# Embedding lookups, pairwise dot-product interactions and a three-layer network

A Trainium2 kernel in raw Bass, and a series of changes to it. Each change is traced through the code, then its result is given.

The kernel looks up 27 embedding rows for each of 512 samples, forms all pairwise dot products, joins them with dense inputs and applies a three-layer network. Tables in `FOUND` are loaded whole; DVE and ACT write one-hot `marks`, and the PE multiplies them with the table split into `high` and `low` (the first half of job 0 with `raw` itself), while GPSIMD gathers the remaining rows and the PE transposes them. PE, DVE and ACT all walk `STEPS`, the list in `ORDER`, and `ring_at` shares PSUM banks among the steps. `PACE` holds chosen gathers back until a semaphore reaches a value. Every dependency between engines is a counted semaphore such as `low_ready`, `marked`, `marks_used`, `taken` or `products`.

## The inputs

The reference program's inputs, by name, type and shape:

~~~text
dense_ctx: float32 [512, 16]
ids: int32 [512, 27]
tbl_0: float32 [1250, 128]
tbl_1: float32 [1000, 128]
tbl_2: float32 [1000, 128]
tbl_3: float32 [1250, 128]
tbl_4: float32 [12500, 128]
tbl_5: float32 [12500, 128]
tbl_6: float32 [1250, 128]
tbl_7: float32 [125000, 128]
tbl_8: float32 [1000, 128]
tbl_9: float32 [12500, 128]
tbl_10: float32 [1250, 128]
tbl_11: float32 [1250, 128]
tbl_12: float32 [1000, 128]
tbl_13: float32 [1250, 128]
tbl_14: float32 [12500, 128]
tbl_15: float32 [1000, 128]
tbl_16: float32 [12500, 128]
tbl_17: float32 [1000, 128]
tbl_18: float32 [1000, 128]
tbl_19: float32 [1250, 128]
tbl_20: float32 [1250, 128]
tbl_21: float32 [12500, 128]
tbl_22: float32 [1000, 128]
tbl_23: float32 [1000, 128]
tbl_24: float32 [1250, 128]
tbl_25: float32 [1000, 128]
tbl_26: float32 [12500, 128]
W_top1: float32 [367, 512]
b_top1: float32 [512]
W_top2: float32 [512, 256]
b_top2: float32 [256]
W_top3: float32 [256, 1]
~~~

## The kernel

This version passes the check below.

~~~python
from contextlib import ExitStack
import concourse.bass as bass
from concourse import mybir
F32 = mybir.dt.float32
F32R = mybir.dt.float32r
I32 = mybir.dt.int32
ALU = mybir.AluOpType
ACT = mybir.ActivationFunctionType
B, F, D = 512, 27, 128
DENSE, H1, H2 = 16, 512, 256
P = 128
STRIP = 32
BANK = 512
M1, M2 = H1 // P, H2 // P
TILES = [(b, P) for b in range(0, B, P)]
TP = 125
TP_EVEN = TP // 16 * 16
FOUND = [(1, 0, 8), (2, 0, 8), (8, 0, 8), (12, 0, 8), (15, 0, 8), (17, 0, 8), (18, 0, 8), (22, 0, 8), (23, 0,
         8), (25, 0, 8), (0, 128, 10), (3, 128, 10)]
JOBS = [(s0, B - s0) for _, s0, _ in FOUND]
CHUNKS = [c for _, _, c in FOUND]
MOST = max(CHUNKS)
NEEDED = [len([1 for s0, _ in JOBS if s0 <= b0]) for b0, _ in TILES]
MARK_SIZE = 1024
def chunks(n):
    return 1 << (MARK_SIZE // n).bit_length() - 1
UNITS = [(j, c, c + chunks(n)) for j, (_, n) in enumerate(JOBS) for c in range(0, CHUNKS[j], chunks(n))]
def units_of(j):
    return [u for u in UNITS if u[0] == j]
HALF = [units_of(j)[(len(units_of(j)) + 1) // 2][1] for j in range(len(JOBS))]
def chunks_in(j, h):
    return (0, HALF[j]) if h == 0 else (HALF[j], CHUNKS[j])
def units_in(j, h):
    return [u for u in units_of(j) if (u[1] >= HALF[j]) == bool(h)]
BY_ACT = [u for u in UNITS if u[0] >= 1 and u[2] == CHUNKS[u[0]]]
BY_DVE = [u for u in UNITS if u not in BY_ACT]
MB = 8
MARK_BUFS, RAW_BUFS, SPLIT_BUFS, ROW_BUFS = MB, 3, 3, 2
IDS_BANKS, AWAY_BUFS = 3, 2
def through(units, j):
    return len([u for u in units if u[0] <= j])
def lows(j):
    return j + 1
PLACES = [f for f in range(F) if f not in [x for x, _, _ in FOUND]] + [f for f, _, _ in FOUND[::-1]]
def place_of(j):
    return F - 1 - j
N_GATHERED = [F - n for n in NEEDED]
SLOTS = max(N_GATHERED)
AT_ID = [sum(N_GATHERED[:i]) for i in range(len(TILES))]
PER_BANK = BANK // P
F_PITCH = -(-F // PER_BANK) * PER_BANK
GROUPS = [[range(g, min(g + PER_BANK, ng)) for g in range(0, ng, PER_BANK)] for ng in N_GATHERED]
RING_BANKS = 3
K_STEPS = (F - 1) // 2
PAIRS = F * K_STEPS
BLOCKS = -(-(PAIRS + DENSE) // P)
PAIRS_IN = [min(P, PAIRS - c * P) for c in range(BLOCKS)]
K_IN = [min(P, PAIRS + DENSE - c * P) for c in range(BLOCKS)]
DENSE_AT = PAIRS_IN[-1]
EARLY = P // K_STEPS + 1
MIDDLE = 2 * P // K_STEPS + 1
WARM_FIRST = 5
WARM_SECOND = 0
GRAM_PARTS = 4
ORDER = """
find 0 0, find 0 1, find 1 0, find 1 1, turn 0 0, find 2 0, find 2 1, find 3 0, find 3 1, find 4 0
turn 0 1, find 4 1, turn 0 2, find 5 0, turn 0 3, find 5 1, turn 0 4, find 6 0, find 6 1, find 7 0
find 7 1, turn 1 0, find 8 0, find 8 1, find 9 0, turn 1 1, find 9 1, find 10 0, turn 1 2, turn 1 3
find 10 1, gram 0 0, gram 0 1, find 11 0, gram 0 2, gram 0 3, find 11 1, turn 2 0, turn 2 1, gram 1 0
gram 1 1, gram 1 2, pairs 0 0, pairs 0 1, turn 2 2, pairs 0 2, gram 1 3, turn 2 3, l1 0 0, l1 0 1
l1 0 2, l1 0 3, l1 0 4, gram 2 0, gram 2 1, gram 2 2, pairs 1 0, turn 3 0, pairs 1 1, pairs 1 2
l2 0 0, l2 0 1, gram 2 3, l3 0, l1 1 0, turn 3 1, l1 1 1, l1 1 2, l1 1 3, l1 1 4, l2 1 0, pairs 2 0
l2 1 1, pairs 2 1, pairs 2 2, turn 3 2, l3 1, l1 2 0, turn 3 3, l1 2 1, gram 3 0, gram 3 1, l1 2 2
l1 2 3, l1 2 4, gram 3 2, gram 3 3, l2 2 0, l2 2 1, pairs 3 0, pairs 3 1, l3 2, pairs 3 2, l1 3 0
l1 3 1, l1 3 2, l1 3 3, l1 3 4, l2 3 0, l2 3 1, l3 3
"""
def steps():
    words = [w.split() for w in ORDER.replace("\n", ",").split(",") if w.strip()]
    return [(kind, *(int(n) for n in at)) for kind, *at in words]
STEPS = steps()
PACE = """
8 marks_used 1, 10 marks_used 3, 12 marks_used 6, 14 marks_used 8, 16 marks_used 10, 18 marks_used 13
20 marks_used 15, 22 marks_used 18, 24 marks_used 20, 26 turned 4, 28 marks_used 25, 30 marks_used 27
32 marks_used 30, 34 turned 6, 36 marks_used 35, 38 marks_used 38, 40 turned 9, 42 gram_part 2
44 gram_part 3, 46 marks_used 50, 48 gram_part 5, 50 products 2, 52 l1_done 1, 54 gram_part 7, 56 paired 6
58 products 3, 60 l1_done 7
"""
def paces():
    rows = [w.split() for w in PACE.replace("\n", ",").split(",") if w.strip()]
    return {int(gather): (of, int(value)) for gather, of, value in rows}
def takes(step):
    kind, i, *part = step
    if kind == "find":
        return [(kind, i)] if part[0] == 0 else []
    if kind in ("l1", "l2"):
        return [(kind, i, m) for m in range(M1 if kind == "l1" else M2)] if part[0] == 0 else []
    return [] if kind == "gram" else [step]
RING = [use for s in STEPS for use in takes(s)]
MOVED = [s for s in STEPS if s[0] == "turn" or s[0] == "find" and s[2] == 1]
TURNS = [s for s in STEPS if s[0] == "turn"]
def in_ring(moved):
    return RING.index(moved[:2] if moved[0] == "find" else moved)
LAST_OF = [max(e for e, s in enumerate(MOVED)
               if (s[1] <= i if s[0] == "turn" else JOBS[s[1]][0] <= TILES[i][0])) for i in range(len(TILES))]
FIRST_RING = max(in_ring(s) for s in MOVED[:LAST_OF[0] + 1]) + 1
LAST_OF[0] = max(e for e, s in enumerate(MOVED) if in_ring(s) < FIRST_RING)
LATE_RING = len([use for s in STEPS[:STEPS.index(("find", len(JOBS) - 1, 1))] for use in takes(s)])
def ring_at(use):
    e = RING.index(use)
    if e >= LATE_RING:
        at = (e - LATE_RING) % (IDS_BANKS + RING_BANKS)
        return RING_BANKS + 2 + at if at < IDS_BANKS else at - IDS_BANKS
    return e % (RING_BANKS + 2 if e < FIRST_RING else RING_BANKS)
def marks_order():
    made, used, before = 0, 0, []
    for s in STEPS:
        n = min(len(UNITS), used + MARK_BUFS)
        before.append(UNITS[made:n])
        made = max(made, n)
        if s[0] == "find":
            used += len(units_in(s[1], s[2]))
    return before
def build(nc, ids, found_ids, tables, w1, w2, small, denseT, out):
    ctx = ExitStack()
    with ctx:
        def sb(name, shape, dt=F32):
            return ctx.enter_context(nc.sbuf_tensor(name, shape, dt))
        def pb(name, shape):
            return ctx.enter_context(nc.psum_tensor(name, shape, F32))
        def sem(name):
            return ctx.enter_context(nc.semaphore(name))
        ids_sb = sb("ids_sb", [P, sum(N_GATHERED)], I32)
        rows = sb("rows", [P, ROW_BUFS, SLOTS, D])
        rowsT = sb("rowsT", [P, B, F_PITCH])
        rowsT_f = rowsT[:, :, :].rearrange("p b f -> p f b")
        raw = sb("raw", [TP, RAW_BUFS, MOST * D])
        high = sb("high", [TP, SPLIT_BUFS, MOST * D], F32R)
        low = sb("low", [TP, SPLIT_BUFS, MOST * D], F32R)
        fids = sb("fids", [len(FOUND), B], I32)
        fids_r = sb("fids_r", [P, B], F32R)
        pick = sb("pick", [P, len(FOUND)], F32R)
        row_no_i = {c: sb(f"row_no_i{c}", [P, c], I32) for c in sorted(set(CHUNKS))}
        row_no = {c: sb(f"row_no{c}", [P, c]) for c in sorted(set(CHUNKS))}
        away = sb("away", [TP, AWAY_BUFS, MARK_SIZE])
        marks = sb("marks", [TP, MARK_BUFS, MARK_SIZE], F32R)
        gram = sb("gram", [P, F + K_STEPS, STRIP])
        pairs = sb("pairs", [P, F, K_STEPS])
        pairs_flat = pairs[:, :, :].rearrange("p a k -> p (a k)")
        zT = sb("zT", [P, BLOCKS, B])
        w1_sb = sb("w1_sb", [P, BLOCKS, H1])
        w2_sb = sb("w2_sb", [P, M1, H2])
        small_sb = sb("small_sb", [P, M1 + M2 + M2])
        b1_sb, b2_sb, w3_sb = small_sb[:, 0:M1], small_sb[:, M1:M1 + M2], small_sb[:, M1 + M2:]
        h1T = sb("h1T", [P, M1, P])
        h2T = sb("h2T", [P, M2, P])
        y_sb = sb("y_sb", [1, B])
        ident = sb("ident", [P, P])
        still = sb("still", [P, P])
        ring = pb("ring", [P, RING_BANKS, BANK])
        ids_ps = pb("ids_ps", [P, IDS_BANKS, BANK])
        gram_ps = pb("gram_ps", [P, STRIP, STRIP])
        ids_in = sem("ids_in")
        fids_in = sem("fids_in")
        first_half_in = [sem(f"first_half_in{h}") for h in range(2)]
        raw_in = [sem(f"raw_in{r}") for r in range(RAW_BUFS)]
        w1_in = sem("w1_in")
        w2_in = sem("w2_in")
        small_in = sem("small_in")
        dense_in = sem("dense_in")
        still_ready = sem("still_ready")
        ident_zero = sem("ident_zero")
        ident_ready = sem("ident_ready")
        row_no_made = sem("row_no_made")
        row_no_ready = sem("row_no_ready")
        gram_cleared = sem("gram_cleared")
        pick_ready = sem("pick_ready")
        fids_cleared = sem("fids_cleared")
        fids_ready = sem("fids_ready")
        row_in = [[sem(f"row_in{r}_{s}") for s in range(SLOTS)] for r in range(ROW_BUFS)]
        high_ready = sem("high_ready")
        low_ready = sem("low_ready")
        spread = sem("spread")
        first_marked = sem("first_marked")
        marked = sem("marked")
        marked_too = sem("marked_too")
        away_ready = sem("away_ready")
        marks_used = sem("marks_used")
        turned = sem("turned")
        taken = sem("taken")
        products = sem("products")
        gram_part = sem("gram_part")
        regrouped = sem("regrouped")
        repeated = sem("repeated")
        early_ready = sem("early_ready")
        middle_ready = sem("middle_ready")
        late_ready = sem("late_ready")
        paired = sem("paired")
        z_ready = sem("z_ready")
        z_ready_too = sem("z_ready_too")
        l1_done = sem("l1_done")
        h1_ready = sem("h1_ready")
        l2_done = sem("l2_done")
        h2_ready = sem("h2_ready")
        h2_ready_too = sem("h2_ready_too")
        l3_done = sem("l3_done")
        y_ready = sem("y_ready")
        out_done = sem("out_done")
        def ring_bank(use):
            at = ring_at(use)
            if at < RING_BANKS:
                return ring[:, at, :]
            if at >= RING_BANKS + 2:
                return ids_ps[:, at - RING_BANKS - 2, :]
            at = (at - RING_BANKS) * STRIP // 2
            return gram_ps[:, at:at + STRIP // 2, :].rearrange("p g j -> p (g j)")
        def mark_of(unit, c):
            n = JOBS[unit[0]][1]
            return marks[:, UNITS.index(unit) % MARK_BUFS, (c - unit[1]) * n:(c - unit[1] + 1) * n]
        def marks_of(unit):
            j, c0, c1 = unit
            return marks[:, UNITS.index(unit) % MARK_BUFS, 0:(c1 - c0) * JOBS[j][1]].rearrange(
                "p (c b) -> p c b", c=c1 - c0)
        def window(n, a0, a1):
            flat = gram[0:n, :, :].rearrange("p j i -> p (j i)")
            start = flat[:, (a0 + 1) * STRIP + a0:]
            return bass.AP(start.tensor, start.offset,
                           [list(start.ap[0]), [STRIP + 1, a1 - a0], [STRIP, K_STEPS]])
        block = ctx.enter_context(nc.Block())
        @block.sync
        def _(sp):
            sp.dma_start(ids_sb[:, :], ids).then_inc(ids_in, 16)
            for k, (f, _, c) in enumerate(FOUND):
                if k >= RAW_BUFS:
                    sp.wait_ge(low_ready, lows(k - RAW_BUFS))
                    if k == RAW_BUFS:
                        sp.wait_ge(marks_used, len(units_in(0, 0)))
                whole = tables[f].rearrange("(p r) d -> p (r d)", r=c)
                if k == 0:
                    for h in range(2):
                        d0, d1 = (x * D for x in chunks_in(k, h))
                        for p0, p1 in ((0, TP_EVEN), (TP_EVEN, TP)):
                            sp.dma_start(raw[p0:p1, k, d0:d1], whole[p0:p1, d0:d1]).then_inc(first_half_in[h], 16)
                else:
                    for p0, p1 in ((0, TP_EVEN), (TP_EVEN, TP)):
                        sp.dma_start(raw[p0:p1, k % RAW_BUFS, 0:c * D],
                                     whole[p0:p1, :]).then_inc(raw_in[k % RAW_BUFS], 16)
                if k == 1:
                    sp.dma_start(small_sb[:, :], small).then_inc(small_in, 16)
                if k == 4:
                    sp.dma_start(zT[DENSE_AT:DENSE_AT + DENSE, BLOCKS - 1, :], denseT).then_inc(dense_in, 16)
                if 4 <= k < 4 + BLOCKS:
                    c = k - 4
                    whole_16 = K_IN[c] // 16 * 16
                    for p0, p1 in ((0, whole_16), (whole_16, K_IN[c])):
                        if p1 > p0:
                            sp.dma_start(w1_sb[p0:p1, c, :], w1[c * P + p0:c * P + p1, :]).then_inc(w1_in, 16)
                if k == 4 + BLOCKS:
                    sp.dma_start(w2_sb[:, :, :], w2.rearrange("(m p) n -> p m n", p=P)).then_inc(w2_in, 16)
            sp.wait_ge(y_ready, len(TILES))
            sp.dma_start(out, y_sb[:, :]).then_inc(out_done, 16)
            sp.wait_ge(out_done, 16)
        @block.gpsimd
        def _(pool):
            nc.gpsimd.memset(still[:, :], 0.0).then_inc(still_ready, 1)
            nc.gpsimd.memset(ident[:, :], 0.0).then_inc(ident_zero, 1)
            pool.wait_ge(ident_zero, 1)
            nc.gpsimd.affine_select(out=ident[:, :], in_=ident[:, :], compare_op=ALU.not_equal, fill=1.0,
                                    base=0, pattern=[[-1, P]], channel_multiplier=1).then_inc(ident_ready, 1)
            for c in row_no_i:
                nc.gpsimd.iota(row_no_i[c][:, :], pattern=[[1, c]], base=0,
                               channel_multiplier=c).then_inc(row_no_made, 1)
            for i, (_, n) in enumerate(TILES):
                if i == 0:
                    pool.wait_ge(ids_in, 16)
                for s in range(N_GATHERED[i]):
                    if i >= ROW_BUFS and s % PER_BANK == 0:
                        pool.wait_ge(turned, TURNS.index(("turn", i - ROW_BUFS, s // PER_BANK)) + 1)
                    of, value = paces().get(AT_ID[i] + s, ("", 0))
                    if of == "marks_used":
                        pool.wait_ge(marks_used, value)
                    if of == "turned":
                        pool.wait_ge(turned, value)
                    if of == "l1_done":
                        pool.wait_ge(l1_done, value)
                    if of == "paired":
                        pool.wait_ge(paired, value)
                    if of == "gram_part":
                        pool.wait_ge(gram_part, value)
                    if of == "products":
                        pool.wait_ge(products, value)
                    nc.gpsimd.indirect_dma_start(
                        out=rows[0:n, i % ROW_BUFS, s, :], out_offset=None, in_=tables[PLACES[s]],
                        in_offset=bass.IndirectOffsetOnAxis(ap=ids_sb[0:n, AT_ID[i] + s:AT_ID[i] + s + 1], axis=0),
                    ).then_inc(row_in[i % ROW_BUFS][s], 16)
        @block.tensor
        def _(pe):
            def use_ring(use):
                at = RING.index(use)
                held = [x for x in RING[:at] if ring_at(x) == ring_at(use)]
                if held:
                    kind, i, *part = held[-1]
                    if kind == "pairs":
                        wait_z(i, part[0])
                    elif kind == "l1":
                        pe.wait_ge(h1_ready, M1 * i + part[0] + 1)
                    elif kind == "l2":
                        wait_h2(i, part[0])
                    elif kind == "l3":
                        pe.wait_ge(y_ready, i + 1)
                    else:
                        pe.wait_ge(taken, MOVED.index(("find", i, 1) if kind == "find" else held[-1]) + 1)
                return ring_bank(use)
            def wait_z(i, c):
                if c == 1:
                    pe.wait_ge(z_ready_too, i + 1)
                else:
                    pe.wait_ge(z_ready, 2 * i + c // 2 + 1)
            def wait_h2(i, m):
                pe.wait_ge(h2_ready_too if m else h2_ready, i + 1)
            def spread_ids(j):
                b0, n = JOBS[j]
                if j >= IDS_BANKS:
                    pe.wait_ge(marked, through(BY_DVE, j - IDS_BANKS))
                if j - IDS_BANKS >= 1:
                    pe.wait_ge(away_ready, j - IDS_BANKS)
                nc.tensor.matmul(ids_ps[:, j % IDS_BANKS, 0:n], pick[:, j:j + 1].to_broadcast([P, P]), fids_r[:, b0:b0 + n],
                                 start=True, stop=True).then_inc(spread, 1)
            def warm(times, bank):
                for _ in range(times):
                    nc.tensor.matmul(bank[:, 0:P], still[:, :], still[:, :], start=True, stop=True)
            pe.wait_ge(still_ready, 1)
            warm(WARM_FIRST, ring[:, 0, :])
            pe.wait_ge(fids_ready, 1)
            pe.wait_ge(pick_ready, 1)
            for j in range(IDS_BANKS):
                spread_ids(j)
            warm(WARM_SECOND, ring[:, 0, :])
            pe.wait_ge(ident_ready, 1)
            pe.wait_ge(gram_cleared, 1)
            for step in STEPS:
                kind, i = step[:2]
                if kind == "find":
                    _, n = JOBS[i]
                    half = step[2]
                    bank = use_ring(("find", i)) if half == 0 else ring_bank(("find", i))
                    if (i, half) == (0, 0):
                        pe.wait_ge(first_half_in[0], 32)
                    else:
                        pe.wait_ge(low_ready, lows(i))
                    for unit in units_in(i, half):
                        _, c0, c1 = unit
                        if c1 == CHUNKS[i] and i + IDS_BANKS < len(JOBS):
                            spread_ids(i + IDS_BANKS)
                        if unit in BY_ACT:
                            pe.wait_ge(marked_too, BY_ACT.index(unit) + 1)
                        elif unit == UNITS[0]:
                            pe.wait_ge(first_marked, 1)
                        else:
                            pe.wait_ge(marked, BY_DVE.index(unit) + 1)
                        for c in range(c0, c1):
                            if unit == UNITS[0] and c == c0 + 1:
                                pe.wait_ge(marked, 1)
                            if (i, half) == (0, 0):
                                last = nc.tensor.matmul(bank[:, 0:n], raw[:, 0, c * D:(c + 1) * D],
                                                        mark_of(unit, c).bitcast(F32), start=c == 0, stop=False)
                                continue
                            for part in (high, low):
                                last = nc.tensor.matmul(
                                    bank[:, 0:n], part[:, i % SPLIT_BUFS, c * D:(c + 1) * D], mark_of(unit, c),
                                    start=c == 0 and part is high, stop=c == CHUNKS[i] - 1 and part is low)
                        last.then_inc(marks_used, 1)
                elif kind == "turn":
                    n = TILES[i][1]
                    bank = use_ring(step)
                    for m, s in enumerate(GROUPS[i][step[2]]):
                        pe.wait_ge(row_in[i % ROW_BUFS][s], 16 * (i // ROW_BUFS + 1))
                        last = nc.tensor.transpose(bank[:, m * n:(m + 1) * n],
                                                   rows[0:n, i % ROW_BUFS, s, :], ident[0:n, 0:n])
                    last.then_inc(turned, 1)
                elif kind == "gram":
                    b0, n = TILES[i]
                    part = step[2]
                    if part == 0:
                        pe.wait_ge(taken, LAST_OF[i] + 1)
                        if i >= 1:
                            pe.wait_ge(regrouped, 2 * i)
                    for g in range(part * STRIP // GRAM_PARTS, (part + 1) * STRIP // GRAM_PARTS):
                        for s in range(n // STRIP):
                            places = rowsT[:, b0 + s * STRIP + g, 0:F]
                            last = nc.tensor.matmul(gram_ps[s * STRIP:s * STRIP + F, g, 0:F], places, places,
                                                    start=True, stop=True)
                    last.then_inc(products if part == GRAM_PARTS - 1 else gram_part, 1)
                elif kind == "pairs":
                    n = TILES[i][1]
                    bank = use_ring(step)
                    c = step[2]
                    if c == 0:
                        pe.wait_ge(early_ready, i + 1)
                    elif c == 1:
                        pe.wait_ge(middle_ready, i + 1)
                    else:
                        pe.wait_ge(late_ready, i + 1)
                    nc.tensor.transpose(bank[0:PAIRS_IN[c], 0:n], pairs_flat[0:n, c * P:c * P + PAIRS_IN[c]],
                                        ident[0:n, 0:n]).then_inc(paired, 1)
                elif kind == "l1":
                    b0, n = TILES[i]
                    part = step[2]
                    if part == 0:
                        if i == 0:
                            pe.wait_ge(w1_in, 16 * (BLOCKS + 1))
                            pe.wait_ge(dense_in, 16)
                        banks = [use_ring(use) for use in takes(step)]
                        wait_z(i, 0)
                        for m in range(M1):
                            nc.tensor.matmul(banks[m][:, 0:n], w1_sb[0:K_IN[0], 0, m * P:(m + 1) * P],
                                             zT[0:K_IN[0], 0, b0:b0 + n], start=True, stop=False)
                    else:
                        m = part - 1
                        for c in range(1, BLOCKS):
                            if m == 0:
                                wait_z(i, c)
                            last = nc.tensor.matmul(ring_bank(("l1", i, m))[:, 0:n],
                                                    w1_sb[0:K_IN[c], c, m * P:(m + 1) * P],
                                                    zT[0:K_IN[c], c, b0:b0 + n],
                                                    start=False, stop=c == BLOCKS - 1)
                        last.then_inc(l1_done, 1)
                elif kind == "l2":
                    n = TILES[i][1]
                    half = step[2]
                    if i == 0 and half == 0:
                        pe.wait_ge(w2_in, 16)
                    if half == 0:
                        banks = [use_ring(use) for use in takes(step)]
                    else:
                        banks = [ring_bank(("l2", i, m)) for m in range(M2)]
                    for c in range(half * M1 // 2, (half + 1) * M1 // 2):
                        pe.wait_ge(h1_ready, M1 * i + c + 1)
                        for m in range(M2):
                            last = nc.tensor.matmul(banks[m][:, 0:n], w2_sb[:, c, m * P:(m + 1) * P],
                                                    h1T[:, c, 0:n], start=c == 0, stop=c == M1 - 1)
                            if c == M1 - 1:
                                last.then_inc(l2_done, 1)
                elif kind == "l3":
                    n = TILES[i][1]
                    bank = use_ring(step)
                    for c in range(M2):
                        wait_h2(i, c)
                        last = nc.tensor.matmul(bank[0:1, 0:n], w3_sb[:, c:c + 1], h2T[:, c, 0:n],
                                                start=c == 0, stop=c == M2 - 1)
                    last.then_inc(l3_done, 1)
        @block.vector
        def _(dve):
            nc.vector.memset(gram_ps[:, :, :], 0.0).then_inc(gram_cleared, 1)
            nc.vector.memset(fids_r[:, :].bitcast(F32), 0.0).then_inc(fids_cleared, 1)
            dve.wait_ge(ident_ready, 1)
            nc.vector.tensor_copy(pick[:, :], ident[:, 0:len(FOUND)]).then_inc(pick_ready, 1)
            dve.wait_ge(fids_cleared, 1)
            dve.wait_ge(fids_in, 16)
            nc.vector.tensor_copy(fids_r[0:len(FOUND), :], fids[:, :]).then_inc(fids_ready, 1)
            dve.wait_ge(row_no_made, len(row_no))
            for c in row_no:
                nc.vector.tensor_copy(row_no[c][:, :], row_no_i[c][:, :]).then_inc(row_no_ready, 1)
            dve.wait_ge(row_no_ready, len(row_no))
            def subtract(j):
                dve.wait_ge(high_ready, j + 1)
                d0, d1 = (HALF[0] if j == 0 else 0) * D, CHUNKS[j] * D
                nc.vector.tensor_tensor(low[:, j % SPLIT_BUFS, d0:d1], raw[:, j % RAW_BUFS, d0:d1],
                                        high[:, j % SPLIT_BUFS, d0:d1].bitcast(F32),
                                        ALU.subtract).then_inc(low_ready, 1)
            def mark(unit):
                j, c0, c1 = unit
                n = JOBS[j][1]
                u = UNITS.index(unit)
                if c0 == 0:
                    dve.wait_ge(spread, j + 1)
                    if j >= 1:
                        dve.wait_ge(away_ready, j)
                if u >= MARK_BUFS:
                    dve.wait_ge(marks_used, u - MARK_BUFS + 1)
                if u == 0:
                    nc.vector.tensor_tensor(mark_of(unit, 0), ids_ps[0:TP, 0, 0:n],
                                            row_no[CHUNKS[j]][0:TP, 0:1].to_broadcast([TP, n]),
                                            ALU.is_equal).then_inc(first_marked, 1)
                    c0 = 1
                which = row_no[CHUNKS[j]][0:TP, c0:c1].rearrange("p (c o) -> p c o", o=1)
                index = ids_ps[0:TP, j % IDS_BANKS, 0:n].rearrange("p (o b) -> p o b", o=1)
                nc.vector.tensor_tensor(marks_of(unit)[:, c0 - c1:, :], index.to_broadcast([TP, c1 - c0, n]),
                                        which.to_broadcast([TP, c1 - c0, n]), ALU.is_equal).then_inc(marked, 1)
                if u != 0 and c0 == (HALF[0] if j == 0 else 0):
                    subtract(j)
            for step, units in zip(STEPS, marks_order()):
                kind, i, *more = step
                for unit in units:
                    if unit in BY_DVE:
                        mark(unit)
                if kind == "gram" and more[0] == GRAM_PARTS - 1:
                    n = TILES[i][1]
                    dve.wait_ge(products, i + 1)
                    if i >= 1:
                        dve.wait_ge(late_ready, i)
                        dve.wait_ge(paired, BLOCKS * i)
                    for j0, j1 in ((0, K_STEPS), (K_STEPS, F)):
                        nc.vector.transpose(gram[0:n, j0:j1, :], gram_ps[0:n, :, j0:j1].rearrange("p s j -> p j s"),
                                            ).then_inc(regrouped, 1)
                    dve.wait_ge(regrouped, 2 * i + 2)
                    nc.vector.tensor_copy(pairs[0:n, 0:EARLY, :], window(n, 0, EARLY)).then_inc(early_ready, 1)
                    dve.wait_ge(repeated, i + 1)
                    nc.vector.tensor_copy(pairs[0:n, EARLY:MIDDLE, :],
                                          window(n, EARLY, MIDDLE)).then_inc(middle_ready, 1)
                elif kind == "pairs":
                    b0, n = TILES[i]
                    c = more[0]
                    if c != 1:
                        dve.wait_ge(paired, BLOCKS * i + c + 1)
                        nc.vector.tensor_copy(zT[0:PAIRS_IN[c], c, b0:b0 + n],
                                              ring_bank(step)[0:PAIRS_IN[c], 0:n]).then_inc(z_ready, 1)
                elif kind == "l2" and more[0] == 1:
                    n = TILES[i][1]
                    if i == 0:
                        dve.wait_ge(small_in, 16)
                    dve.wait_ge(l2_done, M2 * i + 2)
                    nc.vector.tensor_scalar(h2T[:, 1, 0:n], ring_bank(("l2", i, 1))[:, 0:n], b2_sb[:, 1:2], 0.0,
                                            ALU.add, ALU.max).then_inc(h2_ready_too, 1)
        @block.scalar
        def _(act):
            nc.scalar.dma_start(fids[:, :], found_ids).then_inc(fids_in, 16)
            act.wait_ge(ident_ready, 1)
            nc.scalar.activation(h2T[:, 0, 0:1], ident[:, 0:1], ACT.Abs)
            def split(k):
                if k >= RAW_BUFS:
                    act.wait_ge(raw_in[k % RAW_BUFS], 32 * (k // RAW_BUFS + (k % RAW_BUFS > 0)))
                else:
                    act.wait_ge(raw_in[k], 32)
                if k >= SPLIT_BUFS:
                    act.wait_ge(marks_used, through(UNITS, k - SPLIT_BUFS))
                nc.scalar.copy(high[:, k % SPLIT_BUFS, 0:CHUNKS[k] * D],
                               raw[:, k % RAW_BUFS, 0:CHUNKS[k] * D]).then_inc(high_ready, 1)
            def distances(unit):
                j, c0, c1 = unit
                n = JOBS[j][1]
                if j == 1:
                    act.wait_ge(row_no_ready, len(row_no))
                act.wait_ge(spread, j + 1)
                if j - AWAY_BUFS >= 1:
                    act.wait_ge(marked_too, j - AWAY_BUFS)
                for c in range(c0, c1):
                    last = nc.scalar.activation(away[:, j % AWAY_BUFS, (c - c0) * n:(c - c0 + 1) * n],
                                                ids_ps[0:TP, j % IDS_BANKS, 0:n],
                                                ACT.Abs, bias=row_no[CHUNKS[j]][0:TP, c:c + 1], scale=-1.0)
                last.then_inc(away_ready, 1)
            def mark(unit):
                j, c0, c1 = unit
                n = JOBS[j][1]
                u = UNITS.index(unit)
                act.wait_ge(away_ready, j)
                if u >= MARK_BUFS:
                    act.wait_ge(marks_used, u - MARK_BUFS + 1)
                nc.scalar.activation(marks[:, u % MARK_BUFS, 0:(c1 - c0) * n],
                                     away[:, j % AWAY_BUFS, 0:(c1 - c0) * n], ACT.Relu, bias=1.0, scale=-1.0).then_inc(marked_too, 1)
            distances(BY_ACT[0])
            act.wait_ge(first_half_in[1], 32)
            nc.scalar.copy(high[:, 0, HALF[0] * D:CHUNKS[0] * D],
                           raw[:, 0, HALF[0] * D:CHUNKS[0] * D]).then_inc(high_ready, 1)
            mark(BY_ACT[0])
            distances(BY_ACT[1])
            turns = 0
            for step, units in zip(STEPS, marks_order()):
                kind, i = step[:2]
                for unit in units:
                    if unit[1] == 0 and unit[0] + 1 < SPLIT_BUFS:
                        split(unit[0] + 1)
                if kind == "find" and step[2] == 1:
                    b0, n = JOBS[i]
                    if i + 3 < len(JOBS):
                        distances(BY_ACT[i + 2])
                    act.wait_ge(marks_used, through(UNITS, i))
                    nc.scalar.copy(rowsT_f[:, place_of(i), b0:b0 + n],
                                   ring_bank(("find", i))[:, 0:n]).then_inc(taken, 1)
                    if i + 2 < len(JOBS):
                        mark(BY_ACT[i + 1])
                    if i + SPLIT_BUFS < len(JOBS):
                        split(i + SPLIT_BUFS)
                elif kind == "turn":
                    b0, n = TILES[i]
                    group = GROUPS[i][step[2]]
                    turns += 1
                    act.wait_ge(turned, turns)
                    src = ring_bank(step)[:, 0:len(group) * n]
                    nc.scalar.copy(rowsT[:, b0:b0 + n, group[0]:group[-1] + 1],
                                   src.rearrange("p (f b) -> p b f", b=n)).then_inc(taken, 1)
                elif kind == "gram" and step[2] == GRAM_PARTS - 1:
                    n = TILES[i][1]
                    act.wait_ge(regrouped, 2 * i + 1)
                    nc.scalar.copy(gram[0:n, F:F + K_STEPS, K_STEPS:F],
                                   gram[0:n, 0:K_STEPS, K_STEPS:F]).then_inc(repeated, 1)
                    act.wait_ge(repeated, i + 1)
                    act.wait_ge(regrouped, 2 * i + 2)
                    nc.scalar.copy(pairs[0:n, MIDDLE:F, :], window(n, MIDDLE, F)).then_inc(late_ready, 1)
                elif kind == "pairs" and step[2] == 1:
                    b0, n = TILES[i]
                    act.wait_ge(paired, BLOCKS * i + 2)
                    nc.scalar.copy(zT[0:PAIRS_IN[1], 1, b0:b0 + n],
                                   ring_bank(step)[0:PAIRS_IN[1], 0:n]).then_inc(z_ready_too, 1)
                elif kind == "l1" and step[2] > 0:
                    n = TILES[i][1]
                    m = step[2] - 1
                    if i == 0 and m == 0:
                        act.wait_ge(small_in, 16)
                    act.wait_ge(l1_done, M1 * i + m + 1)
                    nc.scalar.activation(h1T[:, m, 0:n], ring_bank(("l1", i, m))[:, 0:n], ACT.Relu,
                                         bias=b1_sb[:, m:m + 1]).then_inc(h1_ready, 1)
                elif kind == "l2" and step[2] == 1:
                    n = TILES[i][1]
                    act.wait_ge(l2_done, M2 * i + 1)
                    nc.scalar.activation(h2T[:, 0, 0:n], ring_bank(("l2", i, 0))[:, 0:n], ACT.Relu,
                                         bias=b2_sb[:, 0:1]).then_inc(h2_ready, 1)
                elif kind == "l3":
                    b0, n = TILES[i]
                    act.wait_ge(l3_done, i + 1)
                    nc.scalar.copy(y_sb[0:1, b0:b0 + n], ring_bank(step)[0:1, 0:n]).then_inc(y_ready, 1)
def kernel(**inputs):
    import concourse.bacc as bacc
    import numpy as np
    from concourse.bass_utils import run_bass_kernel_spmd
    order = []
    for a in range(F):
        for k in range(1, K_STEPS + 1):
            low, high = sorted((PLACES[a], PLACES[(a + k) % F]))
            order.append(high * (high - 1) // 2 + low)
    order += range(PAIRS, PAIRS + DENSE)
    ids = np.asarray(inputs["ids"])
    w1 = np.asarray(inputs["W_top1"])
    b1, b2, w3 = (np.asarray(inputs[n]) for n in ("b_top1", "b_top2", "W_top3"))
    arrays = {
        "ids": np.concatenate([ids[b0:b0 + n, PLACES[:ng]] for (b0, n), ng in zip(TILES, N_GATHERED)], axis=1),
        "found_ids": np.ascontiguousarray(ids[:, [f for f, _, _ in FOUND]].T),
        **{f"tbl_{f}": np.asarray(inputs[f"tbl_{f}"]) for f in range(F)},
        "w1": np.ascontiguousarray(w1[order]),
        "w2": np.asarray(inputs["W_top2"]),
        "small": np.concatenate([x.reshape(-1, P).T for x in (b1, b2, w3)], axis=1),
        "denseT": np.ascontiguousarray(np.asarray(inputs["dense_ctx"]).T),
    }
    nc = bacc.Bacc("TRN2", target_bir_lowering=False, num_devices=1)
    at = {n: nc.dram_tensor(n, a.shape, mybir.dt.from_np(a.dtype), kind="ExternalInput").ap()
          for n, a in arrays.items()}
    out = nc.dram_tensor("y", (1, B), F32, kind="ExternalOutput").ap()
    build(nc, at["ids"], at["found_ids"], [at[f"tbl_{f}"] for f in range(F)],
          at["w1"], at["w2"], at["small"], at["denseT"], out)
    result = run_bass_kernel_spmd(nc, [arrays], core_ids=[0])
    return result.results[0]["y"].reshape(B, 1)
~~~

## The check

Each version is built for the chip and then run in the instruction-level simulator with its race detector on. The run must end, and the outputs must be finite and agree with the reference within bounds. A version can fail by a data race (a PSUM bank conflict among them), a semaphore race, a deadlock, NaN or inf, wrong values, a read of memory that it has not written, or a refusal by the build. The simulator fills memory that was never written with NaN and refuses most reads of bytes that still belong to an earlier tile.

## Change 1, to the kernel above

~~~diff
--- before.py
+++ after.py
@@ -40,7 +40,7 @@
 def through(units, j):
     return len([u for u in units if u[0] <= j])
 def lows(j):
-    return j + 1
+    return 2 * j + 1
 PLACES = [f for f in range(F) if f not in [x for x, _, _ in FOUND]] + [f for f, _, _ in FOUND[::-1]]
 def place_of(j):
     return F - 1 - j
@@ -66,13 +66,13 @@
 find 0 0, find 0 1, find 1 0, find 1 1, turn 0 0, find 2 0, find 2 1, find 3 0, find 3 1, find 4 0
 turn 0 1, find 4 1, turn 0 2, find 5 0, turn 0 3, find 5 1, turn 0 4, find 6 0, find 6 1, find 7 0
 find 7 1, turn 1 0, find 8 0, find 8 1, find 9 0, turn 1 1, find 9 1, find 10 0, turn 1 2, turn 1 3
-find 10 1, gram 0 0, gram 0 1, find 11 0, gram 0 2, gram 0 3, find 11 1, turn 2 0, turn 2 1, gram 1 0
-gram 1 1, gram 1 2, pairs 0 0, pairs 0 1, turn 2 2, pairs 0 2, gram 1 3, turn 2 3, l1 0 0, l1 0 1
-l1 0 2, l1 0 3, l1 0 4, gram 2 0, gram 2 1, gram 2 2, pairs 1 0, turn 3 0, pairs 1 1, pairs 1 2
-l2 0 0, l2 0 1, gram 2 3, l3 0, l1 1 0, turn 3 1, l1 1 1, l1 1 2, l1 1 3, l1 1 4, l2 1 0, pairs 2 0
-l2 1 1, pairs 2 1, pairs 2 2, turn 3 2, l3 1, l1 2 0, turn 3 3, l1 2 1, gram 3 0, gram 3 1, l1 2 2
-l1 2 3, l1 2 4, gram 3 2, gram 3 3, l2 2 0, l2 2 1, pairs 3 0, pairs 3 1, l3 2, pairs 3 2, l1 3 0
-l1 3 1, l1 3 2, l1 3 3, l1 3 4, l2 3 0, l2 3 1, l3 3
+find 10 1, gram 0 0, gram 0 1, gram 0 2, gram 0 3, find 11 0, find 11 1, turn 2 0, pairs 0 0
+pairs 0 1, pairs 0 2, turn 2 1, gram 1 0, gram 1 1, gram 1 2, gram 1 3, l1 0 0, l1 0 1, l1 0 2
+l1 0 3, l1 0 4, pairs 1 0, pairs 1 1, pairs 1 2, turn 2 2, l2 0 0, l2 0 1, l1 1 0, l1 1 1, l1 1 2
+turn 2 3, l1 1 3, l1 1 4, l3 0, gram 2 0, gram 2 1, gram 2 2, gram 2 3, l2 1 0, l2 1 1, turn 3 0
+l3 1, pairs 2 0, pairs 2 1, pairs 2 2, l1 2 0, l1 2 1, l1 2 2, turn 3 1, l1 2 3, l1 2 4, turn 3 2
+turn 3 3, gram 3 0, gram 3 1, gram 3 2, gram 3 3, l2 2 0, l2 2 1, pairs 3 0, pairs 3 1, pairs 3 2
+l3 2, l1 3 0, l1 3 1, l1 3 2, l1 3 3, l1 3 4, l2 3 0, l2 3 1, l3 3
 """
 def steps():
     words = [w.split() for w in ORDER.replace("\n", ",").split(",") if w.strip()]
@@ -138,7 +138,7 @@
         low = sb("low", [TP, SPLIT_BUFS, MOST * D], F32R)
         fids = sb("fids", [len(FOUND), B], I32)
         fids_r = sb("fids_r", [P, B], F32R)
-        pick = sb("pick", [P, len(FOUND)], F32R)
+        pick = sb("pick", [P, len(FOUND), P], F32R)
         row_no_i = {c: sb(f"row_no_i{c}", [P, c], I32) for c in sorted(set(CHUNKS))}
         row_no = {c: sb(f"row_no{c}", [P, c]) for c in sorted(set(CHUNKS))}
         away = sb("away", [TP, AWAY_BUFS, MARK_SIZE])
@@ -323,7 +323,9 @@
                     pe.wait_ge(marked, through(BY_DVE, j - IDS_BANKS))
                 if j - IDS_BANKS >= 1:
                     pe.wait_ge(away_ready, j - IDS_BANKS)
-                nc.tensor.matmul(ids_ps[:, j % IDS_BANKS, 0:n], pick[:, j:j + 1].to_broadcast([P, P]), fids_r[:, b0:b0 + n],
+                if j == IDS_BANKS:
+                    pe.wait_ge(pick_ready, 2)
+                nc.tensor.matmul(ids_ps[:, j % IDS_BANKS, 0:n], pick[:, j, :], fids_r[:, b0:b0 + n],
                                  start=True, stop=True).then_inc(spread, 1)
             def warm(times, bank):
                 for _ in range(times):
@@ -346,7 +348,7 @@
                     if (i, half) == (0, 0):
                         pe.wait_ge(first_half_in[0], 32)
                     else:
-                        pe.wait_ge(low_ready, lows(i))
+                        pe.wait_ge(low_ready, lows(i) - 1 + half)
                     for unit in units_in(i, half):
                         _, c0, c1 = unit
                         if c1 == CHUNKS[i] and i + IDS_BANKS < len(JOBS):
@@ -450,10 +452,13 @@
                     last.then_inc(l3_done, 1)
         @block.vector
         def _(dve):
+            def pick_for(j0, j1):
+                nc.vector.tensor_copy(pick[:, j0:j1, :], ident[:, j0:j1].rearrange("p (k o) -> p k o", o=1)
+                                      .to_broadcast([P, j1 - j0, P])).then_inc(pick_ready, 1)
             nc.vector.memset(gram_ps[:, :, :], 0.0).then_inc(gram_cleared, 1)
             nc.vector.memset(fids_r[:, :].bitcast(F32), 0.0).then_inc(fids_cleared, 1)
             dve.wait_ge(ident_ready, 1)
-            nc.vector.tensor_copy(pick[:, :], ident[:, 0:len(FOUND)]).then_inc(pick_ready, 1)
+            pick_for(0, IDS_BANKS)
             dve.wait_ge(fids_cleared, 1)
             dve.wait_ge(fids_in, 16)
             nc.vector.tensor_copy(fids_r[0:len(FOUND), :], fids[:, :]).then_inc(fids_ready, 1)
@@ -461,9 +466,9 @@
             for c in row_no:
                 nc.vector.tensor_copy(row_no[c][:, :], row_no_i[c][:, :]).then_inc(row_no_ready, 1)
             dve.wait_ge(row_no_ready, len(row_no))
-            def subtract(j):
+            def subtract(j, h):
                 dve.wait_ge(high_ready, j + 1)
-                d0, d1 = (HALF[0] if j == 0 else 0) * D, CHUNKS[j] * D
+                d0, d1 = (x * D for x in chunks_in(j, h))
                 nc.vector.tensor_tensor(low[:, j % SPLIT_BUFS, d0:d1], raw[:, j % RAW_BUFS, d0:d1],
                                         high[:, j % SPLIT_BUFS, d0:d1].bitcast(F32),
                                         ALU.subtract).then_inc(low_ready, 1)
@@ -486,8 +491,10 @@
                 index = ids_ps[0:TP, j % IDS_BANKS, 0:n].rearrange("p (o b) -> p o b", o=1)
                 nc.vector.tensor_tensor(marks_of(unit)[:, c0 - c1:, :], index.to_broadcast([TP, c1 - c0, n]),
                                         which.to_broadcast([TP, c1 - c0, n]), ALU.is_equal).then_inc(marked, 1)
-                if u != 0 and c0 == (HALF[0] if j == 0 else 0):
-                    subtract(j)
+                if c0 in (0, HALF[j]) and (j, c0) != (0, 0):
+                    subtract(j, int(c0 != 0))
+                if u == 1:
+                    pick_for(IDS_BANKS, len(FOUND))
             for step, units in zip(STEPS, marks_order()):
                 kind, i, *more = step
                 for unit in units:
~~~

This splits the subtraction of each job after job 0 into two halves counted by low_ready, expands pick to a full square per job in two copies, and moves gram, pairs and later steps in ORDER. Two things are to be checked: whether every low_ready wait counts exactly the halves that its reader or overwriter depends on, and whether the waits in PACE can all be met under the new ORDER.

Job 0 subtracts once, because its unit 0 sets `c0 = 1` and only its unit at `HALF[0]` = 4 qualifies. Each later job subtracts twice, since its units at 0 and at `HALF[j]` (4, or 6 with ten chunks) are both in `BY_DVE`. DVE is a strict FIFO (the Trainium skill, "PSUM — Partial Sum Buffer"), so job j's halves bring `low_ready` to 2j and 2j + 1. The PE asks for `lows(i) - 1 + half`, which is exactly 2i or 2i + 1. The sync engine asks for `lows(k - RAW_BUFS)`, every subtraction of the slot's previous job.

A paced gather blocks only turns that read it or a later one. `turn 0 2` follows 20 marks and its tile asks for at most 10. `turn 1 0` follows 32 and five turns, and tile 1 asks for at most 27 and for `turned` 4. `turn 2 0` to `turn 2 3` come after `find 11 1` (50 marks), nine turns and three gram parts. `turn 3 0` follows `gram 2 3`, so `gram_part` is 9, `products` 3 and `l1_done` 8. `turn 3 2` and `turn 3 3` follow nine pairs and twelve `l1_done`. Every wait is met. Jobs 0 to 2 read only the first copy of `pick`, and `spread_ids` waits for `pick_ready` 2 before job 3.

Verdict: it passes the check.

Result: the version passed the check.

## Change 2, on top of change 1

~~~diff
--- before.py
+++ after.py
@@ -81,9 +81,7 @@
 PACE = """
 8 marks_used 1, 10 marks_used 3, 12 marks_used 6, 14 marks_used 8, 16 marks_used 10, 18 marks_used 13
 20 marks_used 15, 22 marks_used 18, 24 marks_used 20, 26 turned 4, 28 marks_used 25, 30 marks_used 27
-32 marks_used 30, 34 turned 6, 36 marks_used 35, 38 marks_used 38, 40 turned 9, 42 gram_part 2
-44 gram_part 3, 46 marks_used 50, 48 gram_part 5, 50 products 2, 52 l1_done 1, 54 gram_part 7, 56 paired 6
-58 products 3, 60 l1_done 7
+32 marks_used 30, 34 turned 6, 36 marks_used 35, 38 products 1, 42 products 2
 """
 def paces():
     rows = [w.split() for w in PACE.replace("\n", ",").split(",") if w.strip()]
@@ -348,7 +346,7 @@
                     if (i, half) == (0, 0):
                         pe.wait_ge(first_half_in[0], 32)
                     else:
-                        pe.wait_ge(low_ready, lows(i) - 1 + half)
+                        pe.wait_ge(low_ready, lows(i))
                     for unit in units_in(i, half):
                         _, c0, c1 = unit
                         if c1 == CHUNKS[i] and i + IDS_BANKS < len(JOBS):
~~~

This makes the first half of each find after job 0 wait for both halves of the subtraction, and shortens the tail of PACE to two waits on products. Two things are to be checked: whether subtract(i, 1) can always run before the PE has used any mark of job i, and whether each products value is reached without a turn that needs the gathers held behind it.

Let s be the number of units in the jobs before i. The unit at `HALF[i]` has index s + 2, or s + 3 with ten chunks, and belongs to DVE. Its `mark` waits for `marks_used` at `u - MARK_BUFS + 1`, so s - 5 or s - 4 where it waits at all. The PE has already brought `marks_used` to s when it reaches `find i 0`. `marks_order` emits units up to `used + MARK_BUFS`, so this unit stands in DVE's list by that step, and all fifty are emitted by `turn 1 2`, ahead of DVE's first wait on `products`. `subtract(i, 1)` further needs `split(i)`, which waits for its load and for marks through job i - 3; what ACT has before it asks for no mark of job i either. The count 2i + 1 is therefore reached with no mark of job i used.

Gather 38 is slot 6 of tile 2 and is read by `turn 2 1`; `gram 0 3`, which posts `products` 1, precedes it and needs no gather past 31. Gather 42 is read by `turn 2 2`. `gram 1 3` precedes that and needs the finds and, through `turn 2 1` before it, gathers up to 39, of which 38 waits for `products` 1. Neither value depends on a gather behind its own wait.

Verdict: it passes the check.

Result: the version passed the check.

## Change 3, to the kernel above

~~~diff
--- before.py
+++ after.py
@@ -21,10 +21,11 @@
 CHUNKS = [c for _, _, c in FOUND]
 MOST = max(CHUNKS)
 NEEDED = [len([1 for s0, _ in JOBS if s0 <= b0]) for b0, _ in TILES]
-MARK_SIZE = 1024
-def chunks(n):
-    return 1 << (MARK_SIZE // n).bit_length() - 1
-UNITS = [(j, c, c + chunks(n)) for j, (_, n) in enumerate(JOBS) for c in range(0, CHUNKS[j], chunks(n))]
+MARK_SIZE, AWAY_SIZE = 1536, 1024
+def edges(j):
+    step = 2 if j == 0 else MARK_SIZE // JOBS[j][1]
+    return [*range(0, CHUNKS[j], step), CHUNKS[j]]
+UNITS = [(j, c0, c1) for j in range(len(JOBS)) for c0, c1 in zip(edges(j), edges(j)[1:])]
 def units_of(j):
     return [u for u in UNITS if u[0] == j]
 HALF = [units_of(j)[(len(units_of(j)) + 1) // 2][1] for j in range(len(JOBS))]
@@ -34,7 +35,7 @@
     return [u for u in units_of(j) if (u[1] >= HALF[j]) == bool(h)]
 BY_ACT = [u for u in UNITS if u[0] >= 1 and u[2] == CHUNKS[u[0]]]
 BY_DVE = [u for u in UNITS if u not in BY_ACT]
-MB = 8
+MB = 6
 MARK_BUFS, RAW_BUFS, SPLIT_BUFS, ROW_BUFS = MB, 3, 3, 2
 IDS_BANKS, AWAY_BUFS = 3, 2
 def through(units, j):
@@ -141,7 +142,7 @@
         pick = sb("pick", [P, len(FOUND)], F32R)
         row_no_i = {c: sb(f"row_no_i{c}", [P, c], I32) for c in sorted(set(CHUNKS))}
         row_no = {c: sb(f"row_no{c}", [P, c]) for c in sorted(set(CHUNKS))}
-        away = sb("away", [TP, AWAY_BUFS, MARK_SIZE])
+        away = sb("away", [TP, AWAY_BUFS, AWAY_SIZE])
         marks = sb("marks", [TP, MARK_BUFS, MARK_SIZE], F32R)
         gram = sb("gram", [P, F + K_STEPS, STRIP])
         pairs = sb("pairs", [P, F, K_STEPS])
~~~

This enlarges mark units to MARK_SIZE 1536 with steps from edges, cuts MARK_BUFS to six, and gives away its own AWAY_SIZE of 1024. Two things are to be checked: whether the last unit of every job in BY_ACT fits one slot of away, and whether every marks_used value in PACE is reached with the new number of UNITS.

The last unit of jobs 1 to 9 is (6, 8) with n = 512, which is 1024 elements. For jobs 10 and 11 it is (8, 10) with n = 384, which is 768. Both fit `AWAY_SIZE`, so `away` holds.

`edges` steps by 2 for job 0, by 1536 // 512 = 3 for jobs 1 to 9 and by 1536 // 384 = 4 for jobs 10 and 11. That gives 4 units, then 9 times 3, then 2 times 3: 37 in all. Each unit increments `marks_used` once, so its final value is 37. `PACE` still contains `38 marks_used 38`, and later `46 marks_used 50`.

Gathers 0 to 37 are issued, since gather 36 asks only for 35. Before gather 38 GPSIMD waits for 38, after `find 11 1` has made the last increment, and never goes on. Gather 38 is slot 6 of tile 2, so the PE waits in `turn 2 1` for `row_in[0][6]` at 32. `turned` stays at 10, ACT waits for 11, later steps get no input, and the sync engine waits for `y_ready`. No remaining instruction can raise `marks_used`, so the machine stops.

Verdict: it deadlocks.

Result: the version deadlocked.

~~~text
DeadlockException: Deadlock detected!
simulate(): machine quiescent with 15 timeline(s) still parked — deadlock:
  Core 0: PL is stuck at I-243 (RegisterMove, just before kernel.py:292): marks_used (Sem161) is 37 and must be >= 38. Everything found on this core that adds to it has run; PE I-838 (Matmult, kernel.py:369) is the last in program order.
  Core 0: ACT is stuck at I-1815 (TensorCopy, kernel.py:590): turned (Sem162) is 10 and must be >= 11. PE I-854 (Matmult, kernel.py:378) would add 1, but comes 1 instruction after I-852, where PE is stuck; 6 more ins
~~~

## Change 4, on top of change 1

~~~diff
--- before.py
+++ after.py
@@ -16,7 +16,7 @@
 TP = 125
 TP_EVEN = TP // 16 * 16
 FOUND = [(1, 0, 8), (2, 0, 8), (8, 0, 8), (12, 0, 8), (15, 0, 8), (17, 0, 8), (18, 0, 8), (22, 0, 8), (23, 0,
-         8), (25, 0, 8), (0, 128, 10), (3, 128, 10)]
+         8), (25, 0, 8), (0, 128, 10), (3, 128, 10), (6, 256, 10)]
 JOBS = [(s0, B - s0) for _, s0, _ in FOUND]
 CHUNKS = [c for _, _, c in FOUND]
 MOST = max(CHUNKS)
@@ -67,12 +67,12 @@
 turn 0 1, find 4 1, turn 0 2, find 5 0, turn 0 3, find 5 1, turn 0 4, find 6 0, find 6 1, find 7 0
 find 7 1, turn 1 0, find 8 0, find 8 1, find 9 0, turn 1 1, find 9 1, find 10 0, turn 1 2, turn 1 3
 find 10 1, gram 0 0, gram 0 1, gram 0 2, gram 0 3, find 11 0, find 11 1, turn 2 0, pairs 0 0
-pairs 0 1, pairs 0 2, turn 2 1, gram 1 0, gram 1 1, gram 1 2, gram 1 3, l1 0 0, l1 0 1, l1 0 2
-l1 0 3, l1 0 4, pairs 1 0, pairs 1 1, pairs 1 2, turn 2 2, l2 0 0, l2 0 1, l1 1 0, l1 1 1, l1 1 2
-turn 2 3, l1 1 3, l1 1 4, l3 0, gram 2 0, gram 2 1, gram 2 2, gram 2 3, l2 1 0, l2 1 1, turn 3 0
-l3 1, pairs 2 0, pairs 2 1, pairs 2 2, l1 2 0, l1 2 1, l1 2 2, turn 3 1, l1 2 3, l1 2 4, turn 3 2
-turn 3 3, gram 3 0, gram 3 1, gram 3 2, gram 3 3, l2 2 0, l2 2 1, pairs 3 0, pairs 3 1, pairs 3 2
-l3 2, l1 3 0, l1 3 1, l1 3 2, l1 3 3, l1 3 4, l2 3 0, l2 3 1, l3 3
+pairs 0 1, pairs 0 2, turn 2 1, gram 1 0, gram 1 1, gram 1 2, gram 1 3, find 12 0, find 12 1, l1 0 0
+l1 0 1, l1 0 2, l1 0 3, l1 0 4, pairs 1 0, pairs 1 1, pairs 1 2, turn 2 2, l2 0 0, l2 0 1, l1 1 0
+l1 1 1, l1 1 2, turn 2 3, l1 1 3, l1 1 4, l3 0, gram 2 0, gram 2 1, gram 2 2, gram 2 3, l2 1 0
+l2 1 1, turn 3 0, l3 1, pairs 2 0, pairs 2 1, pairs 2 2, l1 2 0, l1 2 1, l1 2 2, turn 3 1, l1 2 3
+l1 2 4, turn 3 2, turn 3 3, gram 3 0, gram 3 1, gram 3 2, gram 3 3, l2 2 0, l2 2 1, pairs 3 0
+pairs 3 1, pairs 3 2, l3 2, l1 3 0, l1 3 1, l1 3 2, l1 3 3, l1 3 4, l2 3 0, l2 3 1, l3 3
 """
 def steps():
     words = [w.split() for w in ORDER.replace("\n", ",").split(",") if w.strip()]
@@ -81,9 +81,7 @@
 PACE = """
 8 marks_used 1, 10 marks_used 3, 12 marks_used 6, 14 marks_used 8, 16 marks_used 10, 18 marks_used 13
 20 marks_used 15, 22 marks_used 18, 24 marks_used 20, 26 turned 4, 28 marks_used 25, 30 marks_used 27
-32 marks_used 30, 34 turned 6, 36 marks_used 35, 38 marks_used 38, 40 turned 9, 42 gram_part 2
-44 gram_part 3, 46 marks_used 50, 48 gram_part 5, 50 products 2, 52 l1_done 1, 54 gram_part 7, 56 paired 6
-58 products 3, 60 l1_done 7
+32 marks_used 30, 34 turned 6, 36 marks_used 35, 38 products 1, 42 products 2, 52 products 3
 """
 def paces():
     rows = [w.split() for w in PACE.replace("\n", ",").split(",") if w.strip()]
~~~

This adds a thirteenth found table, with ten chunks over the last 256 rows of the batch, places its find steps after gram 1, and rewrites the tail of PACE. Two things are to be checked: whether the units of job 12 end exactly at CHUNKS[12] so that BY_ACT includes its last one, and whether the products waits can be met before the turns that need those gathers.

Job 12 has n = 512 - 256 = 256 and ten chunks. `chunks(256)` is 4, because 1024 // 256 is 4, so `UNITS` gets (12, 0, 4), (12, 4, 8) and (12, 8, 12). The last one ends at 12 while `CHUNKS[12]` is 10. `HALF[12]` takes index (3 + 1) // 2 = 2, so 8, and `find 12 1` consists of this one unit.

In the PE block `for c in range(c0, c1)` runs c through 8, 9, 10 and 11. At c = 10 the slice `c * D:(c + 1) * D` is 1280 to 1408, and `high` is allocated with `MOST * D` = 1280 columns. The slice lies outside the tensor and the build stops there. A second fault is that `u[2] == CHUNKS[u[0]]` leaves job 12 out of `BY_ACT`, which has 11 entries, while the ACT block indexes `BY_ACT[i + 2]` with i = 9. That block comes after the PE block, so the slice is met first.

The `products` waits are sound: gathers 38, 42 and 52 belong to `turn 2 1`, `turn 2 2` and `turn 3 1`, which follow `gram 0 3`, `gram 1 3` and `gram 2 3`.

Verdict: the build refuses it.

Result: the version was refused by the build.

~~~text
IndexError: slice (Some(1280), Some(1408), None) for dimension 2 is out of range [0, 1280] for [125, 3, 1280]
  line 652, in kernel: build(nc, at["ids"], at["found_ids"], [at[f"tbl_{f}"] for f in range(F)],
  line 293, in build: @block.tensor
  line 369, in _: bank[:, 0:n], part[:, i % SPLIT_BUFS, c * D:(c + 1) * D], mark_of(unit, c),
~~~

## Change 5, on top of change 2

~~~diff
--- before.py
+++ after.py
@@ -16,7 +16,7 @@
 TP = 125
 TP_EVEN = TP // 16 * 16
 FOUND = [(1, 0, 8), (2, 0, 8), (8, 0, 8), (12, 0, 8), (15, 0, 8), (17, 0, 8), (18, 0, 8), (22, 0, 8), (23, 0,
-         8), (25, 0, 8), (0, 128, 10), (3, 128, 10)]
+         8), (25, 0, 8), (0, 128, 10), (3, 128, 10), (6, 256, 10)]
 JOBS = [(s0, B - s0) for _, s0, _ in FOUND]
 CHUNKS = [c for _, _, c in FOUND]
 MOST = max(CHUNKS)
@@ -24,10 +24,10 @@
 MARK_SIZE = 1024
 def chunks(n):
     return 1 << (MARK_SIZE // n).bit_length() - 1
-UNITS = [(j, c, c + chunks(n)) for j, (_, n) in enumerate(JOBS) for c in range(0, CHUNKS[j], chunks(n))]
+UNITS = [(j, c, min(c + chunks(n), CHUNKS[j])) for j, (_, n) in enumerate(JOBS) for c in range(0, CHUNKS[j], chunks(n))]
 def units_of(j):
     return [u for u in UNITS if u[0] == j]
-HALF = [units_of(j)[(len(units_of(j)) + 1) // 2][1] for j in range(len(JOBS))]
+HALF = [units_of(j)[min((len(units_of(j)) + 1) // 2, len(units_of(j)) - 2)][1] for j in range(len(JOBS))]
 def chunks_in(j, h):
     return (0, HALF[j]) if h == 0 else (HALF[j], CHUNKS[j])
 def units_in(j, h):
@@ -67,12 +67,12 @@
 turn 0 1, find 4 1, turn 0 2, find 5 0, turn 0 3, find 5 1, turn 0 4, find 6 0, find 6 1, find 7 0
 find 7 1, turn 1 0, find 8 0, find 8 1, find 9 0, turn 1 1, find 9 1, find 10 0, turn 1 2, turn 1 3
 find 10 1, gram 0 0, gram 0 1, gram 0 2, gram 0 3, find 11 0, find 11 1, turn 2 0, pairs 0 0
-pairs 0 1, pairs 0 2, turn 2 1, gram 1 0, gram 1 1, gram 1 2, gram 1 3, l1 0 0, l1 0 1, l1 0 2
-l1 0 3, l1 0 4, pairs 1 0, pairs 1 1, pairs 1 2, turn 2 2, l2 0 0, l2 0 1, l1 1 0, l1 1 1, l1 1 2
-turn 2 3, l1 1 3, l1 1 4, l3 0, gram 2 0, gram 2 1, gram 2 2, gram 2 3, l2 1 0, l2 1 1, turn 3 0
-l3 1, pairs 2 0, pairs 2 1, pairs 2 2, l1 2 0, l1 2 1, l1 2 2, turn 3 1, l1 2 3, l1 2 4, turn 3 2
-turn 3 3, gram 3 0, gram 3 1, gram 3 2, gram 3 3, l2 2 0, l2 2 1, pairs 3 0, pairs 3 1, pairs 3 2
-l3 2, l1 3 0, l1 3 1, l1 3 2, l1 3 3, l1 3 4, l2 3 0, l2 3 1, l3 3
+pairs 0 1, pairs 0 2, turn 2 1, gram 1 0, gram 1 1, gram 1 2, gram 1 3, find 12 0, find 12 1, l1 0 0
+l1 0 1, l1 0 2, l1 0 3, l1 0 4, pairs 1 0, pairs 1 1, pairs 1 2, turn 2 2, l2 0 0, l2 0 1, l1 1 0
+l1 1 1, l1 1 2, turn 2 3, l1 1 3, l1 1 4, l3 0, gram 2 0, gram 2 1, gram 2 2, gram 2 3, l2 1 0
+l2 1 1, turn 3 0, l3 1, pairs 2 0, pairs 2 1, pairs 2 2, l1 2 0, l1 2 1, l1 2 2, turn 3 1, l1 2 3
+l1 2 4, turn 3 2, turn 3 3, gram 3 0, gram 3 1, gram 3 2, gram 3 3, l2 2 0, l2 2 1, pairs 3 0
+pairs 3 1, pairs 3 2, l3 2, l1 3 0, l1 3 1, l1 3 2, l1 3 3, l1 3 4, l2 3 0, l2 3 1, l3 3
 """
 def steps():
     words = [w.split() for w in ORDER.replace("\n", ",").split(",") if w.strip()]
@@ -81,7 +81,7 @@
 PACE = """
 8 marks_used 1, 10 marks_used 3, 12 marks_used 6, 14 marks_used 8, 16 marks_used 10, 18 marks_used 13
 20 marks_used 15, 22 marks_used 18, 24 marks_used 20, 26 turned 4, 28 marks_used 25, 30 marks_used 27
-32 marks_used 30, 34 turned 6, 36 marks_used 35, 38 products 1, 42 products 2
+32 marks_used 30, 34 turned 6, 36 marks_used 35, 38 products 1, 42 products 2, 52 products 3
 """
 def paces():
     rows = [w.split() for w in PACE.replace("\n", ",").split(",") if w.strip()]
@@ -346,7 +346,7 @@
                     if (i, half) == (0, 0):
                         pe.wait_ge(first_half_in[0], 32)
                     else:
-                        pe.wait_ge(low_ready, lows(i))
+                        pe.wait_ge(low_ready, lows(i) - 1 + half)
                     for unit in units_in(i, half):
                         _, c0, c1 = unit
                         if c1 == CHUNKS[i] and i + IDS_BANKS < len(JOBS):
~~~

This adds a thirteenth found table, clips units to CHUNKS, bounds HALF, adds a products 3 pace, and restores the per-half low_ready wait. Two things are to be checked: whether the unit starting at HALF belongs to BY_DVE for every job so that both subtractions run, and whether products 3 is reached without a turn that needs gather 52 or later.

With the clip, job 12 has units (0, 4), (4, 8) and (8, 10). `HALF` uses index min((len + 1) // 2, len - 2): 2 for four units, 3 for five and 1 for job 12's three, so `HALF[12]` is 4. That index is never the last, and `BY_ACT` holds only last units of jobs 1 and up, so the unit at `HALF` is always in `BY_DVE`. DVE then calls `subtract(j, 0)` at 0 and `subtract(j, 1)` at `HALF[j]`, except that job 0 has only the latter. `low_ready` reaches 2j and 2j + 1, the counts that `lows(i) - 1 + half` asks for, and 25 in the end.

`N_GATHERED` is now 17, 15, 14, 14 and `AT_ID` 0, 17, 32, 46, so gather 52 is read by `turn 3 1` (50 to 53). `gram 2 3` stands before `turn 3 0` and needs tiles up to 2, gathers up to 45. Of those, 38 is held for `gram 0 3`, which precedes `turn 2 1`, and 42 for `gram 1 3`, which precedes `turn 2 2`. `products` 3 comes without gather 52.

Verdict: it passes the check.

Result: the version passed the check.

## Change 6, on top of change 1

~~~diff
--- before.py
+++ after.py
@@ -16,7 +16,7 @@
 TP = 125
 TP_EVEN = TP // 16 * 16
 FOUND = [(1, 0, 8), (2, 0, 8), (8, 0, 8), (12, 0, 8), (15, 0, 8), (17, 0, 8), (18, 0, 8), (22, 0, 8), (23, 0,
-         8), (25, 0, 8), (0, 128, 10), (3, 128, 10)]
+         8), (25, 0, 8), (0, 128, 10), (3, 128, 10), (6, 256, 10)]
 JOBS = [(s0, B - s0) for _, s0, _ in FOUND]
 CHUNKS = [c for _, _, c in FOUND]
 MOST = max(CHUNKS)
@@ -24,10 +24,10 @@
 MARK_SIZE = 1024
 def chunks(n):
     return 1 << (MARK_SIZE // n).bit_length() - 1
-UNITS = [(j, c, c + chunks(n)) for j, (_, n) in enumerate(JOBS) for c in range(0, CHUNKS[j], chunks(n))]
+UNITS = [(j, c, min(c + chunks(n), CHUNKS[j])) for j, (_, n) in enumerate(JOBS) for c in range(0, CHUNKS[j], chunks(n))]
 def units_of(j):
     return [u for u in UNITS if u[0] == j]
-HALF = [units_of(j)[(len(units_of(j)) + 1) // 2][1] for j in range(len(JOBS))]
+HALF = [units_of(j)[min((len(units_of(j)) + 1) // 2, len(units_of(j)) - 2)][1] for j in range(len(JOBS))]
 def chunks_in(j, h):
     return (0, HALF[j]) if h == 0 else (HALF[j], CHUNKS[j])
 def units_in(j, h):
@@ -67,12 +67,12 @@
 turn 0 1, find 4 1, turn 0 2, find 5 0, turn 0 3, find 5 1, turn 0 4, find 6 0, find 6 1, find 7 0
 find 7 1, turn 1 0, find 8 0, find 8 1, find 9 0, turn 1 1, find 9 1, find 10 0, turn 1 2, turn 1 3
 find 10 1, gram 0 0, gram 0 1, gram 0 2, gram 0 3, find 11 0, find 11 1, turn 2 0, pairs 0 0
-pairs 0 1, pairs 0 2, turn 2 1, gram 1 0, gram 1 1, gram 1 2, gram 1 3, l1 0 0, l1 0 1, l1 0 2
-l1 0 3, l1 0 4, pairs 1 0, pairs 1 1, pairs 1 2, turn 2 2, l2 0 0, l2 0 1, l1 1 0, l1 1 1, l1 1 2
-turn 2 3, l1 1 3, l1 1 4, l3 0, gram 2 0, gram 2 1, gram 2 2, gram 2 3, l2 1 0, l2 1 1, turn 3 0
-l3 1, pairs 2 0, pairs 2 1, pairs 2 2, l1 2 0, l1 2 1, l1 2 2, turn 3 1, l1 2 3, l1 2 4, turn 3 2
-turn 3 3, gram 3 0, gram 3 1, gram 3 2, gram 3 3, l2 2 0, l2 2 1, pairs 3 0, pairs 3 1, pairs 3 2
-l3 2, l1 3 0, l1 3 1, l1 3 2, l1 3 3, l1 3 4, l2 3 0, l2 3 1, l3 3
+pairs 0 1, pairs 0 2, turn 2 1, gram 1 0, gram 1 1, gram 1 2, gram 1 3, find 12 0, find 12 1, l1 0 0
+l1 0 1, l1 0 2, l1 0 3, l1 0 4, pairs 1 0, pairs 1 1, pairs 1 2, turn 2 2, l2 0 0, l2 0 1, l1 1 0
+l1 1 1, l1 1 2, turn 2 3, l1 1 3, l1 1 4, l3 0, gram 2 0, gram 2 1, gram 2 2, gram 2 3, l2 1 0
+l2 1 1, turn 3 0, l3 1, pairs 2 0, pairs 2 1, pairs 2 2, l1 2 0, l1 2 1, l1 2 2, turn 3 1, l1 2 3
+l1 2 4, turn 3 2, turn 3 3, gram 3 0, gram 3 1, gram 3 2, gram 3 3, l2 2 0, l2 2 1, pairs 3 0
+pairs 3 1, pairs 3 2, l3 2, l1 3 0, l1 3 1, l1 3 2, l1 3 3, l1 3 4, l2 3 0, l2 3 1, l3 3
 """
 def steps():
     words = [w.split() for w in ORDER.replace("\n", ",").split(",") if w.strip()]
~~~

This adds a thirteenth found table with its find steps after gram 1, clips units to CHUNKS and bounds HALF, leaving PACE as it was. Two things are to be checked: whether every wait in PACE can be met now that N_GATHERED and AT_ID shift the gathers, and whether job 12's units give DVE both halves of subtract and ACT the last unit.

`NEEDED` is 10, 12, 13, 13, so `N_GATHERED` is 17, 15, 14, 14 and `AT_ID` is 0, 17, 32, 46. The pacing of gathers 0 to 39 and `ORDER` up to `turn 2 1` are those of the version it starts from. `turn 2 2` (40 to 43) and `turn 2 3` (44, 45) follow `gram 1 3`, so `turned` 9 and `gram_part` 2 and 3 exist. `turn 3 0` (46 to 49) asks for 50 marks, and `find 12 1` has made 53; it also asks for `gram_part` 5 and has 9. `turn 3 1` (50 to 53) asks for `products` 2 and `l1_done` 1, which `gram 1 3` and `l1 0 1` have given. `turn 3 2` and `turn 3 3` ask for `gram_part` 7, `paired` 6 and `products` 3, after `gram 2 3` and nine pairs. Gather 60 does not exist among 60 gathers, so its entry is never read.

Job 12's units are (0, 4), (4, 8) and (8, 10), and `HALF[12]` is 4. The first two go to DVE and trigger `subtract(12, 0)` and `subtract(12, 1)`. The third ends at `CHUNKS[12]` = 10, so ACT has it as `BY_ACT[11]`, with 512 elements in a 1024-element slot.

Verdict: it passes the check.

Result: the version passed the check.
